# Moving the last two groups' feed-forward residual adds from VectorE to ScalarE copies and GpSimd adds

A Trainium2 kernel in raw Bass, reviewed for correctness before it was run.

## The reference

~~~python
import numpy as np
import jax
import jax.numpy as jnp
def _softmax(x, axis=-1):
    return jax.nn.softmax(x, axis=axis)
def _gelu(x):
    return jax.nn.gelu(x, approximate=True)
def _silu(x):
    return jax.nn.silu(x)
def _sigmoid(x):
    return jax.nn.sigmoid(x)
def _layernorm(x, axis=-1, eps=1e-05):
    m = jnp.mean(x, axis=axis, keepdims=True)
    v = jnp.var(x, axis=axis, keepdims=True)
    return (x - m) / jnp.sqrt(v + eps)
def _scatter_add(tgt, idx, src, axis=0):
    return tgt.at[idx].add(src)
def _segment_sum(src, seg, n):
    return jax.ops.segment_sum(src, seg, n)
kernel_name = 'mk_prb_d1_jaxref_r4_4993da'
def setup_inputs(seed: int=0):
    np.random.seed(seed)
    _w = jnp.asarray
    def _L0_attn_setup():
        import jax, jax.numpy as jnp
        import numpy as np
        EMBED_DIM = 256
        NUM_HEADS = 16
        HEAD_DIM = EMBED_DIM // NUM_HEADS
        LN_EPS = 1e-05
        def _layernorm(x, g, b):
            mu = jnp.mean(x, axis=-1, keepdims=True)
            var = jnp.mean(jnp.square(x - mu), axis=-1, keepdims=True)
            return (x - mu) * jax.lax.rsqrt(var + LN_EPS) * g + b
        key = jax.random.key(seed)
        ks = jax.random.split(key, 5)
        N, L, C = (32, 577, EMBED_DIM)
        x = jax.random.normal(ks[0], (N, L, C), dtype=jnp.float32)
        ln1_g = jnp.ones((C,), dtype=jnp.float32)
        ln1_b = jnp.zeros((C,), dtype=jnp.float32)
        w_in = jax.random.normal(ks[1], (3 * C, C), dtype=jnp.float32) * C ** (-0.5)
        b_in = jax.random.normal(ks[2], (3 * C,), dtype=jnp.float32) * 0.02
        w_out = jax.random.normal(ks[3], (C, C), dtype=jnp.float32) * C ** (-0.5)
        b_out = jax.random.normal(ks[4], (C,), dtype=jnp.float32) * 0.02
        return {'x': x, 'ln1_g': ln1_g, 'ln1_b': ln1_b, 'w_in': w_in, 'b_in': b_in, 'w_out': w_out, 'b_out': b_out}
    _L0_attn_in = _L0_attn_setup()
    def _L0_ffn_setup():
        import jax, jax.numpy as jnp
        import numpy as np
        EMB = 256
        FF = 4 * EMB
        def _ternary(w):
            scale = jnp.maximum(jnp.mean(jnp.abs(w)), 1e-08)
            w_t = jnp.clip(jnp.round(w / scale), -1.0, 1.0)
            return w + jax.lax.stop_gradient(w_t - w)
        key = jax.random.key(seed)
        kx, k1, k2, kb1, kb2 = jax.random.split(key, 5)
        x = jax.random.normal(kx, (4, 512, EMB), dtype=jnp.float32)
        lim1 = 1.0 / np.sqrt(EMB)
        lim2 = 1.0 / np.sqrt(FF)
        W1 = jax.random.uniform(k1, (FF, EMB), jnp.float32, -lim1, lim1)
        b1 = jax.random.uniform(kb1, (FF,), jnp.float32, -lim1, lim1)
        W2 = jax.random.uniform(k2, (EMB, FF), jnp.float32, -lim2, lim2)
        b2 = jax.random.uniform(kb2, (EMB,), jnp.float32, -lim2, lim2)
        return {'x': x, 'W1': W1, 'b1': b1, 'W2': W2, 'b2': b2}
    _L0_ffn_in = _L0_ffn_setup()
    _d = {'L0_attn_x': _L0_attn_in['x'], 'L0_attn_ln1_g': _L0_attn_in['ln1_g'], 'L0_attn_ln1_b': _L0_attn_in['ln1_b'], 'L0_attn_w_in': _L0_attn_in['w_in'], 'L0_attn_b_in': _L0_attn_in['b_in'], 'L0_attn_w_out': _L0_attn_in['w_out'], 'L0_attn_b_out': _L0_attn_in['b_out'], 'L0_ffn_W1': _L0_ffn_in['W1'], 'L0_ffn_b1': _L0_ffn_in['b1'], 'L0_ffn_W2': _L0_ffn_in['W2'], 'L0_ffn_b2': _L0_ffn_in['b2']}
    _x0 = _d['L0_attn_x']
    _d['L0_attn_x'] = jax.random.normal(jax.random.fold_in(jax.random.key(seed), 1), (2, 2048, 256), dtype=_x0.dtype)
    del _x0
    return _d
def reference(L0_attn_x, L0_attn_ln1_g, L0_attn_ln1_b, L0_attn_w_in, L0_attn_b_in, L0_attn_w_out, L0_attn_b_out, L0_ffn_W1, L0_ffn_b1, L0_ffn_W2, L0_ffn_b2):
    def _L0_attn_ref(x, ln1_g, ln1_b, w_in, b_in, w_out, b_out):
        import jax, jax.numpy as jnp
        import numpy as np
        EMBED_DIM = 256
        NUM_HEADS = 16
        HEAD_DIM = EMBED_DIM // NUM_HEADS
        LN_EPS = 1e-05
        def _layernorm(x, g, b):
            mu = jnp.mean(x, axis=-1, keepdims=True)
            var = jnp.mean(jnp.square(x - mu), axis=-1, keepdims=True)
            return (x - mu) * jax.lax.rsqrt(var + LN_EPS) * g + b
        N, L, C = x.shape
        H, D = (NUM_HEADS, HEAD_DIM)
        z = _layernorm(x, ln1_g, ln1_b)
        qkv = z @ w_in.T + b_in
        q, k, v = jnp.split(qkv, 3, axis=-1)
        k = q
        def heads(t):
            return t.reshape(N, L, H, D).transpose(0, 2, 1, 3)
        q, k, v = (heads(q), heads(k), heads(v))
        scale = 1.0 / np.sqrt(D).astype(np.float32)
        scores = jnp.einsum('nhld,nhsd->nhls', q, k) * scale
        attn = jax.nn.softmax(scores, axis=-1)
        out = jnp.einsum('nhls,nhsd->nhld', attn, v)
        out = out.transpose(0, 2, 1, 3).reshape(N, L, C)
        return out @ w_out.T + b_out
    def _L0_ffn_ref(x, W1, b1, W2, b2):
        import jax, jax.numpy as jnp
        import numpy as np
        EMB = 256
        FF = 4 * EMB
        def _ternary(w):
            scale = jnp.maximum(jnp.mean(jnp.abs(w)), 1e-08)
            w_t = jnp.clip(jnp.round(w / scale), -1.0, 1.0)
            return w + jax.lax.stop_gradient(w_t - w)
        h = jnp.einsum('bsd,fd->bsf', x, _ternary(W1)) + b1
        h = jax.nn.gelu(h, approximate=False)
        out = jnp.einsum('bsf,df->bsd', h, _ternary(W2)) + b2
        return out
    x = L0_attn_x
    xn = _layernorm(x, axis=-1)
    x = x + _L0_attn_ref(xn, L0_attn_ln1_g, L0_attn_ln1_b, L0_attn_w_in, L0_attn_b_in, L0_attn_w_out, L0_attn_b_out) + _L0_ffn_ref(xn, L0_ffn_W1, L0_ffn_b1, L0_ffn_W2, L0_ffn_b2)
    return x
_drawn_inputs = setup_inputs
def setup_inputs(seed=0):
    import zlib
    import numpy as np
    out = dict(_drawn_inputs(seed))
    spreads = {'L0_attn_ln1_g': (1.0, 0.6), 'L0_attn_ln1_b': (0.0, 0.8)}
    factors = {'L0_attn_w_in': 8.0,
     'L0_attn_b_in': 8.0,
     'L0_attn_w_out': 8.0,
     'L0_attn_b_out': 64.0,
     'L0_ffn_b1': 25.32,
     'L0_ffn_b2': 64.0}
    for name, (base, spread) in spreads.items():
        noise = np.random.default_rng([zlib.crc32(name.encode()), seed]).standard_normal(out[name].shape)
        drawn = base * np.exp(spread * noise) if base else spread * noise
        out[name] = jnp.asarray(drawn.astype(out[name].dtype))
    for name, factor in factors.items():
        out[name] = (out[name] * factor).astype(out[name].dtype)
    return out
~~~

## The kernel before

This version passed the check below.

Parts that the change does not touch are left out, as marked.

~~~python
from contextlib import ExitStack
import concourse.bass as bass
from concourse import mybir
F32 = mybir.dt.float32
F16 = mybir.dt.float16
I32 = mybir.dt.int32
ALU = mybir.AluOpType
ACT = mybir.ActivationFunctionType
AX = mybir.AxisListType
ds = bass.ds
P = 128
EPS = 1e-5
BANK = 512
ROT = 3
ROWS = 48
KROWS = 50
TILE = 64
TOP = 2.0 ** 12
SHIFT = 2.0 ** 15
EXPONENT = 0x7F800000
XS = 256.0
HTOP = 2.0 ** 14
FS = 2.0 ** 14
AHEAD = 2
STEPS = 4
WARM = 16
KEEP = 8
PERIOD = "BBAPBBAPBBAPBBAP"
def wait(eng, sem, value):
    if not isinstance(value, int) or value > 0:
        eng.wait_ge(sem, value)
def attention_ffn(nc, x, cols, rows, w_qv, w_o, w_1, w_2, ident, out):
    NB, L, C = x.shape
    FF = w_1.shape[1] // (C // P)
    D = 16
    H = C // D
    NH = NB * H
    KC = C // P
    KF = FF // P
    NBLK = L // P
    NCH = L // BANK
    TG = BANK // P
    NT = NB * L // P
    NG = NT // TG
    HC = P // D
    NPER = NBLK // 2
    NA = NBLK * (NCH // 2)
    NE = NBLK * NCH
    W = 2 * BANK
    HALF = BANK // 2
    SCALE = 1.0 / float(D) ** 0.5
# ... lines 52 to 54 left out
    q_dram = nc.dram_tensor("q_parts", (2, C, NB * L), F16, kind="Internal").ap()
    o_dram = nc.dram_tensor("o_heads", (NH, NCH, 2 * D, BANK), F32, kind="Internal").ap()
    r_dram = nc.dram_tensor("o_recip", (NH, NCH, BANK), F32, kind="Internal").ap()
    ctx = ExitStack()
    with ctx:
        def sb(name, shape, dt=F32):
            return ctx.enter_context(nc.sbuf_tensor(name, shape, dt))
        def sem(name):
            return ctx.enter_context(nc.semaphore(name))
# ... lines 64 to 116 left out
        yun = sb("y_unscale", [P, 1])
        xn = sb("xn", [P, TG, C])
        xn_kt = xn[:, :, :].rearrange("p a b -> p (a b)").rearrange("p (k t c) -> p k t c", k=KC, t=TG)
        qt = sb("q_by_factor", [P, KC, BANK])
        f_root = sb("root_of_var", [P, TG])
# ... lines 122 to 148 left out
        def parts_of(g):
            return hp_last if g == NG - 1 else hp
        resid = sb("resid", [P, NT, C])
        v_all = sb("v_all", [P, NT, C])
        key = [sb(f"key{i}", [P, L], F16) for i in range(ROT)]
        qry = [sb(f"qry{i}", [P, L], F16) for i in range(ROT)]
        vst = sb("v_ones", [P, NBLK, 2 * D])
        prob = [w1, w2]
        part_max = [sb(f"part_max{i}", [P, NBLK, 2]) for i in range(2)]
        rise = sb("max_rise", [P, NBLK])
        shift = sb("max_shift", [P, 2, NBLK])
        max_rest = sb("max_rest", [P, NBLK])
        unit = sb("shift_unit", [P, NBLK])
        max_split = sb("max_split", [P, P // NBLK, NBLK], F16)
        max_rows = sb("max_rows", [P, 1, P], F16)
        o_sb = sb("o_evacuated", [P, BANK])
        def flat(t):
            return t[:, :, :].rearrange("p a b -> p (a b)")
        def f32(t, n):
            return flat(t).bitcast(F32)[:, n * BANK:(n + 1) * BANK]
        pieces = [(0, H), (H, H + HC), (H + HC, NH - 1)]
        spread = [t[:, :, :, :].rearrange("p a b c -> p (a b c)").bitcast(F32) for t in (wqp, wvp)] + [wq.rearrange("p k c -> p (k c)")]
        shapes = [((h1 - h0) * L // n, n) for (h0, h1), n in zip(pieces, (2 * P, P, P))]
        sums = [t[0:r, 0:n] for t, (r, n) in zip(spread, shapes)]
        rsum = [t[0:r, 2 * P:2 * P + n] for t, (r, n) in zip(spread, shapes)]
        NT0 = KC * NCH
        NTILE = NT0 + NCH
        HR = P - D
        o_tile = [below_sb[:, n, :] for n in range(4)]
        r_tile = [scr[:, n, :] for n in range(4)]
        o_rest = [flat(t)[0:HR, n * BANK:(n + 1) * BANK] for t in (xn, qt) for n in range(2)]
        r_rest = [f32(t, n)[0:HR, :] for t in (w1t, w2t) for n in range(2)]
        on = [hid[:, n, :].bitcast(F16).rearrange("p (s n) -> p s n", s=2) for n in range(NT0)] + [xt[0][:, s, :, :] for s in range(2)] + on_k
        on_rest = [scr[0:HR, n, :].bitcast(F16).rearrange("p (s n) -> p s n", s=2) for n in range(NCH)]
        o_last = [qp[:, k, :, :].rearrange("p s n -> p (s n)").bitcast(F32) for k in range(2)]
        def o_parts(g, k):
            if g < NCH:
                return on[KC * g + k]
            return on_rest[g - NCH] if k else on[NT0 + g - NCH]
        ps = ctx.enter_context(nc.psum_tensor("ps", [P, 8 * BANK], F32))
        def bank(b, n=1):
# ... lines 190 to 192 left out
        pq = [bank(4), bank(5)]
        pf = [bank(6), bank(7)]
        bound_q, bound_v = pq[0][:, 0:C], pq[0][:, C:2 * C]
        total = [pf[0][:, 0:1], tr_x[0][:, 0:1]]
        bound_o, bias_o = tr_x[1][:, 0:C], bank(3)[:, 0:C]
        bq_rep, bv_rep = bank(3)[:, 0:C], bank(3)[:, C:2 * C]
# ... lines 199 to 232 left out
        s_x2 = sem("x2")
        s_xa = sem("x_part1_staged")
        s_xs = sem("x_part2_staged")
        s_xt = sem("x_parts_transposed")
        s_fc = sem("factor_columns")
        s_fp = sem("factor_replicas")
        s_ft = sem("factors_transposed")
        s_fb = sem("factor_parts_staged")
        s_fx = sem("factor_parts_transposed")
        s_fr = sem("factor_rows")
        s_q = sem("q_psum")
        s_qf = sem("q_by_factor")
        s_qa = sem("q_part1")
        s_q2 = sem("q_part2")
        s_qs = sem("q_stored")
        s_v = sem("v_psum")
        s_vd = sem("v_done")
        s_h = sem("hidden_psum")
        s_g = sem("gelu_done")
        s_h1 = sem("hidden_part1")
        s_h2 = sem("hidden_part2")
        s_f = sem("ffn_psum")
        s_ra = sem("resid_ffn_added")
        s_lh = sem("first_half_loaded")
        s_ld = [sem(f"head_loaded{i}") for i in range(ROT)]
        s_a = sem("pass_a")
        s_r = sem("row_max")
        s_m = sem("row_max_pool")
        s_mp = sem("max_split_pool")
        s_mt = sem("max_squares_transposed")
        s_mr = sem("max_rows_in_place")
        s_b = sem("pass_b")
        s_e = sem("exp_done")
        s_vs = sem("v_staged")
        s_pv = sem("pv_done")
        s_o = sem("o_evacuated")
        s_os = sem("o_stored")
        s_wl = sem("wo_last_loaded")
# ... lines 271 to 288 left out
        s_yd = sem("y_added")
        s_yl = sem("y_last_psum")
        s_lr = sem("last_recip")
        s_ld2 = sem("y_last_added")
        s_out = sem("out_stored")
        BETWEEN = (0, 1, 3, 5)
        BETWEEN_LAST = (1, 2, 3, 4, 5, 6)
        ROWS_AT = (2, 1, 1, 0)
        ROWS_AT_LAST = (2, 2, 2, 0)
        EARLY = 6
        HALF_GROUPS = NG // NB // 2
        HALF_STEPS = NBLK // 2
        assert HALF_STEPS + len(BETWEEN) * (NG - 1 - NG // NB) + EARLY + len(BETWEEN_LAST) == NA
        assert HALF_STEPS == len(BETWEEN) * HALF_GROUPS
        FILL = 2
        def row_step(h, a):
            if h:
                return a // 2, a % 2
            if a < HALF_STEPS:
                return a, 0
            if a < 2 * HALF_STEPS:
                return a - HALF_STEPS, 1
            return a // 2, a % 2
        def tile(c):
            return TILE * (c % 2)
        def a_step(eng, h, v, a):
            pair = pa[a % 2]
            wait(eng, s_r, NA * h + a - 1)
            blk, side = row_step(h, a)
            for j in range(2):
                c = 2 * side + j
# ... lines 320 to 323 left out
        EVAC_AT = 4
        REST_AT = 6
        TURNS = NE
# ... lines 327 to 331 left out
        def pv_half(eng, h, kb, x):
            whole = kb == 0
            if whole and x == 0:
                return
            if x == 0 or whole:
# ... lines 337 to 339 left out
                if kb == 0:
                    wait(eng, s_o, h)
            c0, c1 = (0, BANK) if whole else (x * HALF, (x + 1) * HALF)
            for c in range(NCH):
                mm = eng.matmul(pv[32 * c:32 * c + 2 * D, c0:c1], vst[:, kb, :],
                                prob[kb % 2][:, c * BANK + c0:c * BANK + c1], start=(kb == 0), stop=(kb == NBLK - 1 and x == 1))
            if x:
                mm.then_inc(s_pv, 1)
        def b_chunk(eng, h, v, kb, c):
            i = NCH * kb + c
            if i == 0:
                eng.wait_ge(s_mr, 32 * (h + 1))
            if h == 0 and i == 2:
                eng.wait_ge(s_ra, 2 * NG - 1)
            wait(eng, s_e, NE * h + i - len(pb) + 1)
            r = tile(c)
            eng.matmul(ring_bank(v, i, False), key[v][r:r + KROWS, kb * P:(kb + 1) * P],
                       qry[v][r:r + KROWS, c * BANK:(c + 1) * BANK], start=True, stop=True).then_inc(s_b, 1)
        def pe_head(eng, j, k, fill=None):
            h = j * ROT + k
            first = h == 0
            left = NH - 1 - h
            i, kb, x = 0, -1, 0
            for q in range(NPER):
                steps = iter([(1 if q + AHEAD < NPER else 2, STEPS * ((q + AHEAD) % NPER) + n) for n in range(STEPS)])
                for what in PERIOD:
                    if what == "B":
                        b_chunk(eng, h, k % ROT, i // NCH, i % NCH)
                        i += 1
                    elif what == "P":
# ... lines 370 to 372 left out
                        elif kb >= 0:
                            if first and kb == 0:
                                eng.wait_ge(s_ra, 2 * NG)
                            pv_half(eng, h, kb, x)
                        elif not first:
# ... lines 378 to 407 left out
        def project(eng, n, j):
            g, t = n // 2, 2 * (n % 2) + j
            if j == 0:
# ... lines 411 to 414 left out
                else:
                    eng.wait_ge(s_on, 3 * (NT0 + g - NCH + 1))
                    eng.wait_ge(s_kn, g - NCH + 1)
                wait(eng, s_yd, n)
            terms = [(k, a, b) for k in range(KC) for a, b in ((0, 0), (1, 0), (0, 1))]
            for m, (k, a, b) in enumerate(terms):
# ... lines 421 to 425 left out
        def project_last(eng, m):
            c, t = m // TG, m % TG
            eng.wait_ge(s_o, NH + c)
            if m < 3 * TG - 1:
                wait(eng, s_ld2, m)
            eng.matmul(pl[m][:, 0:C + 1], o_last[c % 2][:, t * P:(t + 1) * P], wl[:, :], start=True, stop=True).then_inc(s_yl, 1)
        def pe_last(eng):
# ... lines 433 to 453 left out
        NPC = 6
        block = ctx.enter_context(nc.Block())
        @block.sync
        def _(sp):
            def load_x(g):
                sp.dma_start(resid[:, g * TG:(g + 1) * TG, :], x_v[g]).then_inc(s_x[g], 16)
            load_x(0)
            sp.dma_start(wqv[:, :, :, :].rearrange("p i k c -> p (i k c)"), w_qv).then_inc(s_wqv, 16)
# ... lines 462 to 481 left out
            def x_parts_in(g):
                sp.wait_ge(s_fb, 3 * g + 1)
                wait(sp, s_fr, g)
                sp.dma_start_transpose(f_parts[:, :, :].rearrange("p s (t n) -> p (s t) n", n=P),
                                       f_rep_parts[:, :, :, :].rearrange("p s t n -> p (s t n)")).then_inc(s_fx, 16)
                sp.wait_ge(s_xs, g)
                wait(sp, s_v, 2 * (g - 1))
                sp.dma_start_transpose(xt[g % 2][:, :, :, :].rearrange("p s k (t n) -> p (s k t) n", n=P),
                                       xs[:, :, :].rearrange("p s n -> p (s n)")).then_inc(s_xt, 16)
# ... lines 491 to 501 left out
            def max_rows_in(h, v):
                sp.wait_ge(s_mp, h + 1)
                wait(sp, s_mr, 32 * h)
                sp.dma_start_transpose(max_rows[:, :, :], max_split[:, :, :].rearrange("p s k -> p (s k)")).then_inc(s_mt, 16)
                sp.wait_ge(s_mt, 16 * (h + 1))
# ... lines 507 to 541 left out
            def load_pair(j):
                sp.wait_ge(s_rw, 16 if KC * j < NT0 else 32)
                wait(sp, s_on, 3 * 2 * (j - 1))
                for n in range(2 * j, 2 * j + 2):
                    h0, c = (n % KC * HC, n // KC) if n < NT0 else (H, n - NT0)
# ... lines 547 to 551 left out
            PIECE_AT = {H + 1: 0, H + HC + 1: 1}
            PAIR_AT = {H + 4 + j: j for j in range(NT0 // 2)}
# ... lines 554 to 575 left out
            for g in range(NG):
                rows = [(0, TG)] if g + 1 < NG else [(t, t + 1) for t in range(TG)]
                sp.wait_ge(s_yd, 2 * (g + 1))
                for t0, t1 in rows:
                    wait(sp, s_ld2, TG * (g - NCH) + t1 if g >= NCH else 0)
                    sp.dma_start(out_v[g][:, t0:t1, :], resid[:, g * TG + t0:g * TG + t1, :]).then_inc(s_out, 16)
            sp.wait_ge(s_out, 16 * (NG - 1 + TG))
        @block.gpsimd
        def _(pool):
# ... lines 585 to 593 left out
            def replicate(g):
                pool.wait_ge(s_fc, 2 * (g + 1))
                pool.tensor_tensor(f_big[:, :], f_col[:, g % 2, :], f_times[:, :], ALU.mult).then_inc(s_fb, 1)
                pool.wait_ge(s_fb, 3 * g - 1 if g else 1)
                big = f_big[:, :].unsqueeze(2).to_broadcast((P, TG, P))
                if g == 0:
                    pool.tensor_copy(f_rep[:, :, :], big).then_inc(s_fp, 1)
                    return
                if g == 1:
                    pool.wait_ge(s_ft, 1)
                else:
                    pool.wait_ge(s_fx, 16 * (g - 1))
                pool.tensor_copy(f_rep_parts[:, 0, :, :], big).then_inc(s_fb, 1)
                pool.wait_ge(s_fb, 3 * g)
                pool.tensor_tensor(f_rep_parts[:, 1, :, :], big, f_rep_parts[:, 0, :, :], ALU.subtract).then_inc(s_fb, 1)
            def factor_rows(g):
                pool.wait_ge(s_fx, 16 * g)
                pool.wait_ge(s_qf, KC * g)
                pool.tensor_tensor(f_row[:, :], f_parts[:, 0, :], f_parts[:, 1, :], ALU.add).then_inc(s_fr, 1)
            rsqrt(0)
            replicate(0)
            pool.wait_ge(s_bv, 1)
            pool.tensor_copy(bve_rep[:, :, :], bve_col[:, :].unsqueeze(2).to_broadcast((P, KC, P))).then_inc(s_br, 1)
            for g in range(1, NG):
                rsqrt(g)
                replicate(g)
                factor_rows(g)
            def add_bias(g):
                pool.wait_ge(s_ra, 2 * (g + 1))
                for t in range(g * TG, (g + 1) * TG):
                    last = pool.tensor_tensor(resid[:, t, :], resid[:, t, :], bias_row[:, :], ALU.add)
                last.then_inc(s_xb, 1)
            def stage(h, n):
                b, hh = h // H, h % H
                k0 = n * NBLK // 2
                pool.tensor_copy(vst[:, k0:k0 + NBLK // 2, 0:D],
                                 v_all[:, ds(b * NBLK + k0, NBLK // 2), ds(hh * D, D)]).then_inc(s_vs, 1)
            def split_max(h):
                low, high = part_max[h % 2][:, :, 0], part_max[h % 2][:, :, 1]
                pool.wait_ge(s_r, NA * (h + 1))
                pool.tensor_tensor(rise[:, :], high, low, ALU.subtract).then_inc(s_m, 1)
                pool.tensor_tensor(shift[:, 0, :], low, unit[:, :], ALU.mult).then_inc(s_m, 1)
                pool.wait_ge(s_m, 4 * h + 1)
                pool.tensor_scalar(shift[:, 1, :], rise[:, :], 0.0, -1.0 / SHIFT, ALU.max, ALU.mult).then_inc(s_m, 1)
                pool.wait_ge(s_m, 4 * h + 3)
                wait(pool, s_mt, 16 * h)
                pool.tensor_tensor(max_split[:, 0, :], shift[:, 0, :], shift[:, 1, :], ALU.add)
                pool.tensor_tensor(max_rest[:, :], shift[:, 0, :], shift[:, 1, :], ALU.add).then_inc(s_m, 1)
                pool.wait_ge(s_m, 4 * h + 4)
                pool.tensor_tensor(max_split[:, 1, :], max_rest[:, :], max_split[:, 0, :], ALU.subtract).then_inc(s_mp, 1)
            pool.wait_ge(s_vd, 2 * NG // NB)
            stage(0, 0)
            stage(0, 1)
            split_max(0)
            pool.wait_ge(s_ov, 1)
            for g in range(NG):
                add_bias(g)
            pool.wait_ge(s_vd, 2 * NG)
            def normalise(j):
                pool.wait_ge(s_ol[j % 2], 64 * (j // 2 + 1))
                for n in range(2 * j, 2 * j + 2):
                    o = o_tile[n % 4]
                    pool.tensor_tensor(o, o, r_tile[n % 4], ALU.mult).then_inc(s_on, 1)
                    pool.wait_ge(s_on, 3 * n + 1)
                    pool.tensor_copy(on[n][:, 0, :], o).then_inc(s_on, 1)
                    pool.wait_ge(s_on, 3 * n + 2)
                    pool.tensor_tensor(on[n][:, 1, :], o, on[n][:, 0, :], ALU.subtract).then_inc(s_on, 1)
            PAIR_AT = {H + 5 + j: j for j in range(NT0 // 2)}
            PAIR_AT.update({H + HC + 5 + j: NT0 // 2 + j for j in range((NTILE - NT0) // 2)})
            for h in range(1, NH):
                pool.wait_ge(s_pv, NBLK * h - NBLK // 2)
                stage(h, 0)
# ... lines 666 to 671 left out
        def _(dve):
# ... lines 673 to 697 left out
            def stats_of(g):
                x = resid[:, g * TG:(g + 1) * TG, :]
                dve.wait_ge(s_x[g], 16)
                for t in range(TG):
# ... lines 702 to 708 left out
                dve.wait_ge(s_ln, 4 * g + 2)
                wait(dve, s_rs, g)
                dve.tensor_scalar(veps[:, 0, :], mv[:, :, 1], EPS, None, ALU.add)
                dve.tensor_scalar(veps[:, 1, :], mv[:, :, 1], 1.0 + EPS, EPS * EPS, ALU.mult, ALU.add).then_inc(s_ln, 1)
            def norm(g):
                x = resid[:, g * TG:(g + 1) * TG, :]
                wait(dve, s_tr, min(g, 1))
                wait(dve, s_vd, 2 * (g - 1))
                dve.wait_ge(s_rs, g + 1)
                dve.tensor_tensor(f_root[:, :], veps[:, 0, :], rstd[:, 0, :], ALU.mult).then_inc(s_fc, 1)
# ... lines 719 to 735 left out
            def stage_second(g):
                dve.wait_ge(s_xa, g)
                wait(dve, s_xt, 16 * (g - 1))
                dve.scalar_tensor_tensor(out=xs[:, 1, :], in0=xn[:, :, :].rearrange("p a b -> p (a b)"), scalar=XS, in1=xs[:, 0, :],
                                         op0=ALU.mult, op1=ALU.subtract).then_inc(s_xs, 1)
            def q_factors(g):
                dve.wait_ge(s_fr, g + 1)
                for k in range(KC):
                    dve.wait_ge(s_q, KC * g + k + 1)
                    dve.scalar_tensor_tensor(out=qt[:, k, :], in0=pq[k], scalar=1.0 / FS, in1=f_row[:, :], op0=ALU.mult,
                                             op1=ALU.mult).then_inc(s_qf, 1)
            def q_seconds(g):
                wait(dve, s_qs, 16 * KC * g)
                for k in range(KC):
                    dve.wait_ge(s_qa, KC * g + k + 1)
                    dve.scalar_tensor_tensor(out=qp[:, k, 1, :], in0=qt[:, k, :], scalar=sbq_col[:, k:k + 1], in1=qp[:, k, 0, :],
                                             op0=ALU.add, op1=ALU.subtract).then_inc(s_q2, 1)
            def add_ffn(g, j):
                r = resid[:, g * TG + 2 * j:g * TG + 2 * j + 2, :]
                dve.wait_ge(s_f, 2 * g + (j + 1 if g < NG - 1 else 2 - j))
                dve.scalar_tensor_tensor(out=r, in0=pf[j].rearrange("p (t c) -> p t c", c=C), scalar=hu[:, 0:1], in1=r,
                                         op0=ALU.mult, op1=ALU.add).then_inc(s_ra, 1)
            def reach_of_q():
                dve.wait_ge(s_abs, 1)
                dve.tensor_tensor(reach[:, :], gabs[:, :], babs[:, :], ALU.add).then_inc(s_sg, 1)
                dve.wait_ge(s_sg, 1)
                for k in range(KC):
                    last = dve.tensor_scalar(reach_rep[:, k, :], ones[:, :], reach[:, k:k + 1], None, ALU.mult)
                last.then_inc(s_sg, 1)
            def sigma():
                dve.wait_ge(s_qb, 1)
                dve.wait_ge(s_abs, 3)
                dve.tensor_tensor(vbound_row[:, :], bound_v, bv_abs[:, :], ALU.add)
                dve.tensor_tensor(bound_row[:, :], bound_q, bq_abs[:, :], ALU.add).then_inc(s_sg, 1)
                dve.wait_ge(s_sg, 3)
                dve.tensor_reduce(bound[:, 0:1], bound_row[:, :], AX.X, ALU.max)
                dve.tensor_scalar(bound[:, 1:2], sum_b1, float(C), None, ALU.add)
                dve.tensor_reduce(bound[:, 2:3], vbound_row[:, :], AX.X, ALU.max).then_inc(s_sg, 1)
                dve.wait_ge(s_sg, 4)
                dve.tensor_scalar(bound[:, :], bound[:, :], 2.0 ** -40, 2.0 ** 60, ALU.max, ALU.min).then_inc(s_sg, 1)
                dve.wait_ge(s_qb, 2)
                dve.tensor_tensor(bqe_col[:, :], b_wq, bq_col, ALU.add)
                dve.tensor_tensor(bve_col[:, :], b_wv, bv_col, ALU.add).then_inc(s_bv, 1)
                dve.wait_ge(s_sg, 5)
                dve.tensor_scalar(floor2[:, :].bitcast(I32), bound[:, :].bitcast(I32), EXPONENT, None,
                                  ALU.bitwise_and).then_inc(s_sg, 1)
                dve.wait_ge(s_sg, 6)
                dve.reciprocal(inv2[:, :], floor2[:, :])
                dve.tensor_scalar(hu[:, :], floor2[:, 1:2], 1.0 / HTOP, None, ALU.mult)
                dve.tensor_scalar(vun[:, :], floor2[:, 2:3], 1.0 / HTOP, None, ALU.mult)
                dve.tensor_scalar(unsig[:, :], floor2[:, 0:1], 1.0 / TOP, None, ALU.mult).then_inc(s_sg, 1)
# ... lines 787 to 806 left out
            def results(g, rows=None):
                for i in range(KF // 2):
                    if rows:
                        rows((ROWS_AT_LAST if g == NG - 1 else ROWS_AT)[i])
                    if g and i == 0:
                        q_seconds(g)
                    dve.wait_ge(s_h1, KF // 2 * g + i + 1)
                    if g == 0 and i == 0:
                        dve.wait_ge(s_wd, 10)
                    part = [p[:, 2 * i:2 * i + 2, :] for p in parts_of(g)]
                    dve.scalar_tensor_tensor(out=part[1], in0=hid[:, 2 * i:2 * i + 2, :], scalar=hs[:, 0:1], in1=part[0],
                                             op0=ALU.mult, op1=ALU.subtract).then_inc(s_h2, 1)
            def max_step(h, a):
                if a == 0:
                    wait(dve, s_m, 4 * (h - 1))
                dve.wait_ge(s_a, NA * h + a + 1)
                blk, side = row_step(h, a)
# ... lines 824 to 842 left out
            results(0)
            steps = iter([(0, a) for a in range(NA)] + [(1, a) for a in range(STEPS * AHEAD)])
            def first_rows(n):
                for _ in range(n):
                    max_step(*next(steps))
            for g in range(1, NG - 1):
                if g == 1:
                    stage_second(1)
                stats_of(g + 1)
                if g == 1:
                    out_scale()
                if g == 2:
                    dve.wait_ge(s_ow, KC + 1)
                    dve.tensor_tensor(wop[:, 1, :, :], wos, wop[:, 0, :, :], ALU.subtract).then_inc(s_op, 1)
                add_ffn(g - 1, 0)
                norm(g + 1)
                add_ffn(g - 1, 1)
                q_factors(g)
                stage_second(g + 1)
                results(g, first_rows if g >= HALF_GROUPS else None)
            g = NG - 1
            first_rows(KF // 2)
            add_ffn(g - 1, 0)
            first_rows(EARLY - KF // 2)
            add_ffn(g - 1, 1)
            q_factors(g)
            results(g, first_rows)
            first_rows(STEPS * AHEAD - 1)
            add_ffn(g, 1)
            first_rows(1)
            def recip(n):
                dve.wait_ge(s_sl, 16 * (n + 1))
                dve.reciprocal(rsum[n], sums[n]).then_inc(s_rc, 1)
            for h in range(1, NH):
                for a in range(STEPS * AHEAD if h == 1 else 0, NA):
                    max_step(h, a)
                    if h == 1 and a == STEPS * AHEAD + 1:
                        add_ffn(NG - 1, 0)
                if h in (H + 3, H + HC + 3):
                    recip(0 if h < H + HC else 1)
            def add_y(n, lasts):
                r = resid[:, 2 * n:2 * n + 2, :]
                dve.wait_ge(s_y, n + 1)
                dve.wait_ge(s_xb, n // 2 + 1)
                wait(dve, s_ld2, lasts)
                dve.scalar_tensor_tensor(out=r, in0=py.rearrange("p (t c) -> p t c", c=C), scalar=yun[:, 0:1], in1=r,
                                         op0=ALU.mult, op1=ALU.add).then_inc(s_yd, 1)
            def normalise_rest(j):
                o = o_rest[j]
                dve.wait_ge(s_kl[j], 32)
                dve.wait_ge(s_on, 3 * NTILE)
                dve.tensor_tensor(o, o, r_rest[j], ALU.mult).then_inc(s_kp, 1)
                dve.wait_ge(s_kp, 2 * j + 1)
# ... lines 896 to 898 left out
            def add_last(m, adds):
# ... lines 900 to 902 left out
                dve.wait_ge(s_yd, adds)
                r = resid[:, NT // NB + m, :]
                dve.scalar_tensor_tensor(out=r, in0=pl[m][:, 0:C], scalar=r_last[:, m:m + 1], in1=r,
                                         op0=ALU.mult, op1=ALU.add).then_inc(s_ld2, 1)
            lasts = 0
            for n in range(NBLK):
# ... lines 909 to 924 left out
        def _(act):
# ... lines 926 to 935 left out
            act.wait_ge(s_col, 16)
            act.activation(gabs[:, :], g_col, ACT.Abs, scale=float(C) ** 0.5)
            act.activation(babs[:, :], b_col, ACT.Abs)
            act.activation(b1abs[:, 0:KF], b1_col, ACT.Abs, accum_out=b1abs[:, KF:KF + 1]).then_inc(s_abs, 1)
# ... lines 940 to 946 left out
            def scaled(w, col, out, part, s):
                for k in range(KC):
                    act.activation(out[:, k, :], w[:, k, :], ACT.Identity, scale=col[:, k:k + 1]).then_inc(s, 1)
                act.wait_ge(s, KC)
                act.activation(part[:, 0, :, :], out, ACT.Copy).then_inc(s, 1)
# ... lines 952 to 954 left out
            def q_first_parts(g):
                for k in range(KC):
                    act.wait_ge(s_qf, KC * g + k + 1)
                    act.activation(qp[:, k, 0, :], qt[:, k, :], ACT.Identity, bias=sbq_col[:, k:k + 1]).then_inc(s_qa, 1)
            def value(g, j):
                act.wait_ge(s_v, 2 * g + j + 1)
                act.wait_ge(s_fc, 2 * (g + 1))
                for t in range(2):
                    last = act.activation(v_all[:, g * TG + 2 * j + t, :], pq[j][:, t * C:(t + 1) * C], ACT.Identity,
                                          scale=f_col[:, g % 2, 2 * j + t:2 * j + t + 1])
                last.then_inc(s_vd, 1)
            def stage_first(g):
                act.wait_ge(s_ln, 4 * g + 4)
                wait(act, s_xt, 16 * (g - 1))
                act.activation(xs[:, 0, :], xn[:, :, :].rearrange("p a b -> p (a b)"), ACT.Copy, scale=XS).then_inc(s_xa, 1)
            def group(g, first):
                if first:
                    act.wait_ge(s_tr, 1)
                    for k in range(KC):
                        act.activation(xt[0][:, 0, k, :], tr_x[k], ACT.Copy, scale=XS).then_inc(s_x1, 1)
                    act.wait_ge(s_sg, 8)
                    scaled(wq, gq_col, wqs, wqp, s_wqs)
                    factor_rows()
                    scaled(wv, gv_col, wvs, wvp, s_wvs)
                    abs_sum(1, w2)
                    act.wait_ge(s_wo, 16)
                    act.activation(abso, wo[:, :, :], ACT.Abs).then_inc(s_oa, 1)
                else:
                    if g == 2:
                        act.wait_ge(s_od, 5)
                        for k in range(KC):
                            act.activation(wos[:, k, :], wo[:, k, :], ACT.Identity, scale=osc[:, 0:1]).then_inc(s_ow, 1)
                        act.wait_ge(s_ow, KC)
                        act.activation(wop[:, 0, :, :], wos, ACT.Copy).then_inc(s_ow, 1)
                    if g + 1 < NG:
                        stage_first(g + 1)
                if first:
                    q_first_parts(g)
                wait(act, s_h2, KF // 2 * g)
                for f in range(KF):
                    act.wait_ge(s_h, KF * g + f + 1)
                    act.activation(hid[:, f, :], pf[f % 2], ACT.Gelu, scale=1.0 / XS, bias=b1_col[:, f:f + 1]).then_inc(s_g, 1)
                    if f == 1 and not first:
                        act.wait_ge(s_q2, KC * g)
                        act.wait_ge(s_qs, 16 * KC * g)
                        q_first_parts(g)
                    if f % 2:
                        if first and f in (1, 3):
                            act.wait_ge(s_wd, 4 if f == 1 else 6)
                        act.wait_ge(s_g, KF * g + f + 1)
                        act.activation(parts_of(g)[0][:, f - 1:f + 1, :], hid[:, f - 1:f + 1, :], ACT.Identity,
                                       scale=hs[:, 0:1]).then_inc(s_h1, 1)
            group(0, True)
            act.wait_ge(s_wvp, 1)
            stage_first(1)
            for j in range(2):
                value(0, j)
            act.wait_ge(s_ob, 1)
            act.activation(bias_row[:, :], bias_o, ACT.Copy).then_inc(s_ov, 1)
            for g in range(1, NG):
                group(g, False)
                for j in range(2):
                    value(g, j)
            def evacuate(h):
                act.wait_ge(s_pv, NBLK * (h + 1))
                wait(act, s_os, 16 * h)
                act.activation(o_sb[:, :], pv, ACT.Copy).then_inc(s_o, 1)
            def evacuate_last(c):
                act.wait_ge(s_pv, NBLK * (NH - 1) + TG * (c + 1))
                wait(act, s_yl, TG * (c - 1))
                act.activation(o_last[c % 2], pv_last[c % 2], ACT.Copy).then_inc(s_o, 1)
            def head(h, k, first=False, last=False):
                for i in range(NE):
                    kb, c = i // NCH, i % NCH
                    act.wait_ge(s_b, NE * h + i + 1)
                    if c == 0 and not (first and kb < 2):
                        act.wait_ge(s_pv, NBLK * h + kb - 1)
                    act.activation(prob[kb % 2][:, c * BANK:(c + 1) * BANK], ring_bank(k, i, last), ACT.Exp,
                                   scale=exp_scale).then_inc(s_e, 1)
                    if i == EVAC_AT and not first:
                        evacuate(h - 1)
                    if last and c == NCH - 1 and kb % TG == 0 and kb:
                        evacuate_last(kb // TG - 1)
            exp_scale = act.alloc_register("exp_scale")
            act.reg_load(exp_scale, esc[0:1, 0:1].bitcast(I32))
            head(0, 0, first=True)
            for h in range(1, NH):
                head(h, h % ROT, last=h == NH - 1)
            evacuate_last(TG - 1)
        @block.tensor
        def _(pe):
            def down_products(g, passes):
                for tiles in passes:
                    for f in range(KF):
                        if len(tiles) > 1 and f % 2 == 0:
                            pe.wait_ge(s_h2, KF // 2 * g + f // 2 + 1)
                        for t in tiles:
                            for i in range(2):
                                mm = pe.matmul(pf[t // 2][:, (t % 2) * C:(t % 2 + 1) * C], parts_of(g)[i][:, f, t * P:(t + 1) * P],
                                               w2t[:, f, :], start=(f == 0 and i == 0), stop=(f == KF - 1 and i == 1))
                            if f == KF - 1 and t % 2:
                                mm.then_inc(s_f, 1)
                            yield t, f
            def ffn_down(g, between=None):
                pe.wait_ge(s_g, KF * (g + 1))
                for t, f in down_products(g, ((0, 2), (1,), (3,))):
                    if between and t % 2 and f % 2:
                        between()
            def abs_total(j):
# ... lines 1064 to 1087 left out
            def group(g, between=None, between_down=None):
                first = g == 0
                xp = parts_x(g)
                if first:
                    pe.wait_ge(s_ln, 4)
                    for k in range(KC):
# ... lines 1094 to 1109 left out
                else:
                    values(g - 1, 1)
                    ffn_down(g - 1, between_down)
                wait(pe, s_vd, 2 * g)
                if first:
                    pe.wait_ge(s_x2, KC)
# ... lines 1116 to 1124 left out
                for f in range(KF):
                    if first and f == KF // 2:
                        pe.wait_ge(s_wd, 6)
                    if f < 2:
                        wait(pe, s_ra, 2 * (g - 1) + f + 1)
                    else:
                        pe.wait_ge(s_g, KF * g + f - 1)
# ... lines 1132 to 1202 left out
def kernel(L0_attn_x, L0_attn_ln1_g, L0_attn_ln1_b, L0_attn_w_in, L0_attn_b_in, L0_attn_w_out, L0_attn_b_out,
# ... lines 1204 to 1224 left out
    args = [nc.dram_tensor(f"in_{n}", a.shape, mybir.dt.from_np(a.dtype), kind="ExternalInput").ap()
            for n, a in arrays.items()]
    out = nc.dram_tensor("out", tuple(L0_attn_x.shape), F32, kind="ExternalOutput").ap()
# ... lines 1228 to 1231 left out
~~~

## The change

The change relieves VectorE around the start of attention by taking the feed-forward adds of groups NG-2 and NG-1 off it. ScalarE empties each `pf` bank into a half of the idle `xn` buffer, applying the `hu` scale, and GpSimd adds that copy into `resid`. `s_ra` now means that a feed-forward PSUM bank has been emptied. A new semaphore, `s_fa`, counts finished copy adds and guards both the reuse of the halves and the bias add.

~~~diff
--- before.py
+++ after.py
@@ -161,8 +161,9 @@
         unit = sb("shift_unit", [P, NBLK])
         max_split = sb("max_split", [P, P // NBLK, NBLK], F16)
         max_rows = sb("max_rows", [P, 1, P], F16)
         o_sb = sb("o_evacuated", [P, BANK])
+        ffn_copy = [xn[:, :, :].rearrange("p a b -> p (a b)")[:, j * BANK:(j + 1) * BANK] for j in range(2)]
         def flat(t):
             return t[:, :, :].rearrange("p a b -> p (a b)")
         def f32(t, n):
             return flat(t).bitcast(F32)[:, n * BANK:(n + 1) * BANK]
@@ -251,9 +252,10 @@
         s_g = sem("gelu_done")
         s_h1 = sem("hidden_part1")
         s_h2 = sem("hidden_part2")
         s_f = sem("ffn_psum")
-        s_ra = sem("resid_ffn_added")
+        s_ra = sem("ffn_psum_emptied")
+        s_fa = sem("ffn_copies_added")
         s_lh = sem("first_half_loaded")
         s_ld = [sem(f"head_loaded{i}") for i in range(ROT)]
         s_a = sem("pass_a")
         s_r = sem("row_max")
@@ -300,8 +302,9 @@
         HALF_STEPS = NBLK // 2
         assert HALF_STEPS + len(BETWEEN) * (NG - 1 - NG // NB) + EARLY + len(BETWEEN_LAST) == NA
         assert HALF_STEPS == len(BETWEEN) * HALF_GROUPS
         FILL = 2
+        COPY_AT = 5
         def row_step(h, a):
             if h:
                 return a // 2, a % 2
             if a < HALF_STEPS:
@@ -617,10 +620,17 @@
             for g in range(1, NG):
                 rsqrt(g)
                 replicate(g)
                 factor_rows(g)
+            def add_copy(g, j, n):
+                r = resid[:, g * TG + 2 * j:g * TG + 2 * j + 2, :]
+                pool.wait_ge(s_ra, 2 * (NG - 2) + n + 1)
+                pool.tensor_tensor(r, r, ffn_copy[j].rearrange("p (t c) -> p t c", c=C), ALU.add).then_inc(s_fa, 1)
             def add_bias(g):
-                pool.wait_ge(s_ra, 2 * (g + 1))
+                if g < NG - 2:
+                    pool.wait_ge(s_ra, 2 * (g + 1))
+                else:
+                    pool.wait_ge(s_fa, 2 * (g - NG + 3))
                 for t in range(g * TG, (g + 1) * TG):
                     last = pool.tensor_tensor(resid[:, t, :], resid[:, t, :], bias_row[:, :], ALU.add)
                 last.then_inc(s_xb, 1)
             def stage(h, n):
@@ -640,14 +650,19 @@
                 pool.tensor_tensor(max_split[:, 0, :], shift[:, 0, :], shift[:, 1, :], ALU.add)
                 pool.tensor_tensor(max_rest[:, :], shift[:, 0, :], shift[:, 1, :], ALU.add).then_inc(s_m, 1)
                 pool.wait_ge(s_m, 4 * h + 4)
                 pool.tensor_tensor(max_split[:, 1, :], max_rest[:, :], max_split[:, 0, :], ALU.subtract).then_inc(s_mp, 1)
+            for j in range(2):
+                add_copy(NG - 2, j, j)
             pool.wait_ge(s_vd, 2 * NG // NB)
             stage(0, 0)
             stage(0, 1)
             split_max(0)
             pool.wait_ge(s_ov, 1)
             for g in range(NG):
+                if g == NG - 1:
+                    for n in range(2):
+                        add_copy(g, 1 - n, 2 + n)
                 add_bias(g)
             pool.wait_ge(s_vd, 2 * NG)
             def normalise(j):
                 pool.wait_ge(s_ol[j % 2], 64 * (j // 2 + 1))
@@ -751,9 +766,9 @@
                     dve.scalar_tensor_tensor(out=qp[:, k, 1, :], in0=qt[:, k, :], scalar=sbq_col[:, k:k + 1], in1=qp[:, k, 0, :],
                                              op0=ALU.add, op1=ALU.subtract).then_inc(s_q2, 1)
             def add_ffn(g, j):
                 r = resid[:, g * TG + 2 * j:g * TG + 2 * j + 2, :]
-                dve.wait_ge(s_f, 2 * g + (j + 1 if g < NG - 1 else 2 - j))
+                dve.wait_ge(s_f, 2 * g + j + 1)
                 dve.scalar_tensor_tensor(out=r, in0=pf[j].rearrange("p (t c) -> p t c", c=C), scalar=hu[:, 0:1], in1=r,
                                          op0=ALU.mult, op1=ALU.add).then_inc(s_ra, 1)
             def reach_of_q():
                 dve.wait_ge(s_abs, 1)
@@ -860,25 +875,18 @@
                 q_factors(g)
                 stage_second(g + 1)
                 results(g, first_rows if g >= HALF_GROUPS else None)
             g = NG - 1
-            first_rows(KF // 2)
-            add_ffn(g - 1, 0)
-            first_rows(EARLY - KF // 2)
-            add_ffn(g - 1, 1)
+            first_rows(EARLY)
             q_factors(g)
             results(g, first_rows)
-            first_rows(STEPS * AHEAD - 1)
-            add_ffn(g, 1)
-            first_rows(1)
+            first_rows(STEPS * AHEAD)
             def recip(n):
                 dve.wait_ge(s_sl, 16 * (n + 1))
                 dve.reciprocal(rsum[n], sums[n]).then_inc(s_rc, 1)
             for h in range(1, NH):
                 for a in range(STEPS * AHEAD if h == 1 else 0, NA):
                     max_step(h, a)
-                    if h == 1 and a == STEPS * AHEAD + 1:
-                        add_ffn(NG - 1, 0)
                 if h in (H + 3, H + HC + 3):
                     recip(0 if h < H + HC else 1)
             def add_y(n, lasts):
                 r = resid[:, 2 * n:2 * n + 2, :]
@@ -966,8 +974,15 @@
             def stage_first(g):
                 act.wait_ge(s_ln, 4 * g + 4)
                 wait(act, s_xt, 16 * (g - 1))
                 act.activation(xs[:, 0, :], xn[:, :, :].rearrange("p a b -> p (a b)"), ACT.Copy, scale=XS).then_inc(s_xa, 1)
+            def copy_ffn(g, j, n):
+                act.wait_ge(s_f, 2 * (NG - 2) + n + 1)
+                if n == 0:
+                    act.wait_ge(s_xs, NG - 1)
+                    act.wait_ge(s_xa, NG - 1)
+                wait(act, s_fa, n - j if n > 1 else 0)
+                act.activation(ffn_copy[j], pf[j], ACT.Identity, scale=hu[:, 0:1]).then_inc(s_ra, 1)
             def group(g, first):
                 if first:
                     act.wait_ge(s_tr, 1)
                     for k in range(KC):
@@ -987,8 +1002,11 @@
                         act.wait_ge(s_ow, KC)
                         act.activation(wop[:, 0, :, :], wos, ACT.Copy).then_inc(s_ow, 1)
                     if g + 1 < NG:
                         stage_first(g + 1)
+                    else:
+                        for j in range(2):
+                            copy_ffn(g - 1, j, j)
                 if first:
                     q_first_parts(g)
                 wait(act, s_h2, KF // 2 * g)
                 for f in range(KF):
@@ -1014,8 +1032,9 @@
             for g in range(1, NG):
                 group(g, False)
                 for j in range(2):
                     value(g, j)
+            copy_ffn(NG - 1, 1, 2)
             def evacuate(h):
                 act.wait_ge(s_pv, NBLK * (h + 1))
                 wait(act, s_os, 16 * h)
                 act.activation(o_sb[:, :], pv, ACT.Copy).then_inc(s_o, 1)
@@ -1030,8 +1049,10 @@
                     if c == 0 and not (first and kb < 2):
                         act.wait_ge(s_pv, NBLK * h + kb - 1)
                     act.activation(prob[kb % 2][:, c * BANK:(c + 1) * BANK], ring_bank(k, i, last), ACT.Exp,
                                    scale=exp_scale).then_inc(s_e, 1)
+                    if first and i == COPY_AT:
+                        copy_ffn(NG - 1, 0, 3)
                     if i == EVAC_AT and not first:
                         evacuate(h - 1)
                     if last and c == NCH - 1 and kb % TG == 0 and kb:
                         evacuate_last(kb // TG - 1)
~~~

## The check

The check is the build for the chip, then a run in the instruction-level simulator with its race detector on. The run must end, and the outputs must be finite and agree with the reference within bounds. The ways it can end:

A. it passes
B. a data race: two accesses to the same memory (SBUF, PSUM or DRAM) that nothing orders, a PSUM bank conflict among them
C. a semaphore race: a wait that different increments can meet, or an increment or clear that is not ordered with a wait and can change what the wait sees
D. deadlock or hang: instructions wait on each other for ever, whether the build finds the cycle, the simulator stops, or the run times out
E. NaN or inf turns up in an output or on the way
F. wrong values: finite, but they differ from the reference by more than the check allows
G. a read of memory that was never written or still holds another tile's data, or an access out of bounds
H. the build refuses the kernel: no space, an operand or instruction that the hardware rules do not allow, or a check of the builder such as low-precision accumulation
I. the chip stops the program with an error

## The review, before the run

Sizes: NG=8, TG=4, KF=8, NBLK=16, NE=64. Copies run in the order (g6,j0,n0), (g6,j1,n1), (g7,j1,n2), (g7,j0,n3).

**`s_ra` counts.** VectorE still increments for groups 0..5, reaching 12, and ScalarE adds 13..16. The two sources are ordered. PE's hidden products of group 6 wait for 11 and 12 before the down products that post `s_f` 13, and the first copy waits for that. PE's waits for 13 and 14 (hidden of group 7), 15 (`b_chunk` i=2) and 16 (first PV) match the bank each copy empties.

**`s_f` order.** The old code took j=1 first in the last group (`2 - j`). The new n=2 waits for 15 with `pf[1]`, and n=3 waits for 16 with `pf[0]`. This is the same mapping.

**`xn` taken over.** Copy n=0 waits for `s_xs` 7 and `s_xa` 7. `stage_second` and `stage_first` each run for groups 1..7, so both counts are reached and the last readers have finished. The later `o_rest` reuse comes many heads on, behind GpSimd's `stage`, the PV products and the evacuations.

**Deadlock.** Copy n=3 follows exp 5. PE issues B4 and B5 before the P slot that first waits for `s_ra` 16, so exp 5 can run. Of the exps, B chunks up to 5 need only early ones. The old VectorE order suggests that `s_f` 16 is posted by the third P slot.

Copy n=3 also waits for `s_fa` ≥ 3. GpSimd reaches that third add after `split_max(0)` and `add_bias(0..6)`, needing only `s_ra` 15. That is slow but has no cycle.

**GpSimd.** `add_bias(6)` waits for `s_fa` 2 and `add_bias(7)` for 4, which are the right counts. GpSimd reads only SBUF. Shapes agree: [P,2,256] against 512 columns.

**`hu`.** ScalarE has waited for `s_sg` 8, after `hu` was written. The arithmetic is the same scale then add in fp32.

**Reuse of `ffn_copy`: the place deserving least trust.** The guard is `wait(act, s_fa, n - j if n > 1 else 0)`.
- n=2, j=1 gives `s_fa` ≥ 1. The half being overwritten is `ffn_copy[1]`, last read by `add_copy(6, 1, 1)`. That is the second GpSimd add, and its completion makes `s_fa` 2. The wait is one short.
- n=3, j=0 gives `s_fa` ≥ 3, where 1 would do. This is safe but too strong.
- The needed value is j+1, that is 2 and then 1.

Another path might order the GpSimd read before ScalarE's second write of `ffn_copy[1]`.
- ScalarE's other wait is `s_f` 15 from PE.
- VectorE's `q_factors(7)` waits on `s_fr`, which GpSimd posts before its copy adds.
- `max_step` of head 1 waits for `s_m` ≥ 0, which is nothing.
- The first later GpSimd signal to reach PE is `split_max(0)` → `s_mp` → `s_mr`, waited for at `b_chunk` i=0.

That path helps only if PE posts `s_f` 15 after B0. The old VectorE code placed `add_ffn(7, 1)` between head 1's max steps 6 and 7. Those belong to pass-A steps issued before `pe_head(0)`. `s_f` 15 therefore very probably precedes B0, although the PE lines that settle it are not shown.

In simulated time the GpSimd read should end long before the overwrite, so values should be correct. A detector that looks for ordering should still report the write against the read.

A 17%, B 71%, C 3%, D 4%, E 0%, F 2%, G 1%, H 2%, I 0%

Forecast: B

## The result

The version failed with a data race.

~~~text
RaceCondition: Single-core race (core 0)
WRITE(xn) without proper synchronization with prior op READ(xn) which is Pool instruction #53, but this WRITE is only synchronized with Pool instructions through #52.
Prior Instruction I-887 :  PL TensorTensor wait:S[ffn_psum_emptied]>=14 out=[dt.float32@resid_set+6656:[[8192, 128], [1, 512]]] in=[dt.float32@resid_set+6656:[[8192, 128], [1, 512]], dt.float32@xn_set+512:[[1024, 128], [1, 512]]] op=AluOpType.add  update:S[ffn_copies_added]++1
Current Instruction I-4581 : ACT Activation wait:S[ffn_copies_added]>=1 out=[dt.float32@xn_set+512:[[1024, 128], [1, 512]]] in=[dt.float32@ps_set+3584:[[4096, 128], [1, 512]], 0, dt.float32@hidden_unscale_set:[[1, 128], [1, 1]], 0] func=ActivationFunctionType.Identity  update:S[ffn_psum_emptied]++1
~~~

## The repair

A later version passed the same check. Against the failing version:

~~~diff
--- before.py
+++ after.py
@@ -974,19 +974,19 @@
             def stage_first(g):
                 act.wait_ge(s_ln, 4 * g + 4)
                 wait(act, s_xt, 16 * (g - 1))
                 act.activation(xs[:, 0, :], xn[:, :, :].rearrange("p a b -> p (a b)"), ACT.Copy, scale=XS).then_inc(s_xa, 1)
             def copy_ffn(g, j, n):
                 act.wait_ge(s_f, 2 * (NG - 2) + n + 1)
                 if n == 0:
                     act.wait_ge(s_xs, NG - 1)
                     act.wait_ge(s_xa, NG - 1)
-                wait(act, s_fa, n - j if n > 1 else 0)
+                wait(act, s_fa, 2 if n > 1 else 0)
                 act.activation(ffn_copy[j], pf[j], ACT.Identity, scale=hu[:, 0:1]).then_inc(s_ra, 1)
             def group(g, first):
                 if first:
                     act.wait_ge(s_tr, 1)
                     for k in range(KC):
                         act.activation(xt[0][:, 0, k, :], tr_x[k], ACT.Copy, scale=XS).then_inc(s_x1, 1)
                     act.wait_ge(s_sg, 8)
                     scaled(wq, gq_col, wqs, wqp, s_wqs)
                     factor_rows()
~~~

## Why

**The fault.** The change parks the feed-forward result of group 6, then of group 7, in the same two halves of `xn`, called `ffn_copy[0]` and `ffn_copy[1]`. ScalarE writes a half, and GpSimd reads it to add it into `resid`. Before group 7's copy overwrites a half, GpSimd must have finished reading group 6's copy from it. The line written to guard this is in `copy_ffn`: `wait(act, s_fa, n - j if n > 1 else 0)`.

**The arithmetic.** With x of shape (2, 2048, 256) and TG = 4, NT is 32 and NG is 8. GpSimd adds group 6 with `for j in range(2): add_copy(NG - 2, j, j)`. The add of half 0 therefore brings `s_fa` to 1, and the add of half 1 brings it to 2.

ScalarE then copies group 7 in the opposite order: `copy_ffn(NG - 1, 1, 2)` first, then `copy_ffn(NG - 1, 0, 3)`.
- n = 2, j = 1 waits for 2 − 1 = 1. That value says half 0 has been read, but this copy writes half 1, which needs 2.
- n = 3, j = 0 waits for 3 − 0 = 3. Its half was free at 1.

The expression `n - j` is short for the copy that needs more and too strict for the other. Group 6 was consumed in the order 0, 1, so half j is free at `s_fa` = j + 1.

**The message.** The prior instruction waits for `ffn_psum_emptied` ≥ 14, which is 2 × 6 + 1 + 1, so it is `add_copy(6, 1, 1)`. Its output starts at `resid_set+6656` = (6 × 4 + 2) × 256, and it reads `xn_set+512`, which is half 1. The current instruction writes `xn_set+512` from `ps_set+3584`, which is bank 7 and so `pf[1]`. Its wait is `S[ffn_copies_added]>=1`, so it is `copy_ffn(7, 1, 2)`.

The detector says the write is ordered with Pool instructions through #52, while the read is #53. A wait for 1 covers the first add and not the second, which fits.

ScalarE's other wait, `s_f` ≥ 15, does not help. Its `s_f` signal comes from PE, and GpSimd's read of half 1 sends no other signal that the detector counted as ordering that write.

**The repair.** It changes one line, to `wait(act, s_fa, 2 if n > 1 else 0)`. For n = 2 the wait rises from 1 to 2, so both group-6 adds have completed before half 1 is overwritten. That is a real ordering of read before write, so it cures the fault and does not merely quiet the detector.

For n = 3 the wait falls from 3 to 2. This part does not bear on the reported race. Half 0 was already free at 1, and ScalarE has already passed a wait for 2 in program order. It does remove a needless dependence of the exp stream on GpSimd's third add. A wait of `j + 1` would give the exact values 2 and 1 (not run).

**Not settled.** The run stopped at this report, so it shows nothing of the output values of the failing version. The passing repair shows that nothing in the change outside the repaired line failed this check. Whether the overwrite would ever overtake the read in time is not shown.

## On a chip

It could do harm: the architecture page of the Trainium skill says the engines run independently and are ordered only by semaphores, so a late GpSimd would add part of group 7's result into two tiles of group 6's `resid`, silently. The code leaves much work between the two accesses, so the overwrite is unlikely to come first; no chip run is shown.

## The review in hindsight

The review named the fault and chose the right letter. The deciding step was evaluating the guard with numbers: "n=2, j=1 gives `s_fa` ≥ 1", set against the second GpSimd add, "its completion makes `s_fa` 2. The wait is one short."

It then looked for another path that might order the read. It found that the one candidate, `split_max(0)` through `s_mr` to `b_chunk`, helps only if `s_f` 15 is posted after B0. It inferred from the old position of `add_ffn(g, 1)` that this was unlikely and said the PE lines were not shown. The report agrees, since the write was ordered only through the earlier Pool instruction. Separating values that probably come out right from a missing order is what led it to B and not F.

## What to carry to other kernels

When a change reuses a small set of buffers and a single counter guards the reuse, write down for each overwrite which increment marks the last read of that very buffer, and compare it with the wait expression evaluated in numbers. Take special care where the second round visits the buffers in a different order from the first, because a formula in the trip index can then be short for one buffer and too strict for another. A wait that comes out too strict for one trip is a reason to recompute the others.
